# A change to a kernel

A Trainium2 kernel in raw Bass. Each change is traced through the code before it is run; then its result is given, and at the end why.

## The inputs

From the reference program:

~~~python
kernel_name = 'mk_metaformer_d1_conv_nchw128_r4_4e395d'
_drawn_inputs = setup_inputs
def setup_inputs(seed: int=0):
    np.random.seed(seed)
    _w = jnp.asarray
    def _rec_inputs():
        import jax
        import jax.numpy as jnp
        _gk = jax.random.key(seed)
        x = -7.109e-05 + 0.9999 * jax.random.normal(jax.random.fold_in(_gk, 1), (8, 32, 64, 64), jnp.float32)
        return x
    x = _rec_inputs()
    def _L0_conv_setup():
        import jax, jax.numpy as jnp
        import numpy as np
        HEADS = 4
        WS = 8
        EPS = 1e-06
        key = jax.random.key(seed)
        k1, k2, k3 = jax.random.split(key, 3)
        B, C, H, W = (8, 32, 64, 64)
        x = jax.random.normal(k1, (B, C, H, W), dtype=jnp.float32)
        norm_w = jnp.ones((C,), dtype=jnp.float32)
        norm_b = jnp.zeros((C,), dtype=jnp.float32)
        qkv_w = jax.random.normal(k2, (3 * C, C), dtype=jnp.float32) * C ** (-0.5)
        qkv_b = jnp.zeros((3 * C,), dtype=jnp.float32)
        proj_w = jax.random.normal(k3, (C, C), dtype=jnp.float32) * C ** (-0.5)
        proj_b = jnp.zeros((C,), dtype=jnp.float32)
        return {'x': x, 'norm_w': norm_w, 'norm_b': norm_b, 'qkv_w': qkv_w, 'qkv_b': qkv_b, 'proj_w': proj_w, 'proj_b': proj_b}
    _L0_conv_all = _L0_conv_setup()
    _L0_conv_in = {k: v for k, v in _L0_conv_all.items() if k in ('norm_w', 'norm_b', 'qkv_w', 'qkv_b', 'proj_w', 'proj_b')}
    del _L0_conv_all
    def _L0_ffn_setup():
        import jax, jax.numpy as jnp
        import numpy as np
        B, N, D, C, E, K = (8, 2048, 32, 32, 8, 2)
        key = jax.random.key(seed)
        k0, k1, k2 = jax.random.split(key, 3)
        x = jax.random.normal(k0, (B, N, D), dtype=jnp.float32)
        router_w = jax.random.normal(k1, (D, E), dtype=jnp.float32) * 0.05
        router_b = jnp.zeros((E,), dtype=jnp.float32)
        expert_w = jax.random.normal(k2, (E, D, C), dtype=jnp.float32) * (1.0 / np.sqrt(D))
        expert_b = jnp.zeros((E, C), dtype=jnp.float32)
        return {'x': x, 'router_w': router_w, 'router_b': router_b, 'expert_w': expert_w, 'expert_b': expert_b}
    _L0_ffn_all = _L0_ffn_setup()
    _L0_ffn_in = {k: v for k, v in _L0_ffn_all.items() if k in ('router_w', 'router_b', 'expert_w', 'expert_b')}
    del _L0_ffn_all
    return {'x': x, 'L0_conv_norm_w': _L0_conv_in['norm_w'], 'L0_conv_norm_b': _L0_conv_in['norm_b'], 'L0_conv_qkv_w': _L0_conv_in['qkv_w'], 'L0_conv_qkv_b': _L0_conv_in['qkv_b'], 'L0_conv_proj_w': _L0_conv_in['proj_w'], 'L0_conv_proj_b': _L0_conv_in['proj_b'], 'L0_ffn_router_w': _L0_ffn_in['router_w'], 'L0_ffn_router_b': _L0_ffn_in['router_b'], 'L0_ffn_expert_w': _L0_ffn_in['expert_w'], 'L0_ffn_expert_b': _L0_ffn_in['expert_b']}
def setup_inputs(seed=0):
    import zlib
    import numpy as np
    out = dict(_drawn_inputs(seed))
    spreads = {'L0_conv_norm_w': (1.0, 0.2),
     'L0_conv_norm_b': (0.0, 0.1),
     'L0_conv_qkv_b': (0.0, 0.1),
     'L0_conv_proj_b': (0.0, 0.1),
     'L0_ffn_router_b': (0.0, 0.1),
     'L0_ffn_expert_b': (0.0, 0.1)}
    factors = {}
    for name, (base, spread) in spreads.items():
        noise = np.random.default_rng([zlib.crc32(name.encode()), seed]).standard_normal(out[name].shape)
        drawn = base * np.exp(spread * noise) if base else spread * noise
        out[name] = jnp.asarray(drawn.astype(out[name].dtype))
    for name, factor in factors.items():
        out[name] = (out[name] * factor).astype(out[name].dtype)
    return out
~~~

## The kernel

This version passes the check below. Parts that the changes do not touch are left out, as marked.

~~~python
from contextlib import ExitStack
import concourse.bass as bass
from concourse import mybir
B, C, H, W = 8, 32, 64, 64
HEADS, WS, E = 4, 8, 8
D = C // HEADS
TOK = WS * WS
NW = W // WS
P = 128
IMG = P // C
GROUPS = B // IMG
CHUNK = WS * W
BANDS = H // WS
CHUNKS = GROUPS * BANDS
QUAD = 4
QUADS = CHUNKS // QUAD
PAIRS = IMG // 2
HALVES = HEADS // 2
SPLITS, SLOTS = 3, 4
# ... lines 20 to 33 left out
def metaformer_block(nc, io):
    x_v = io["x"].rearrange("(g b) c y x -> g (b c) (y x)", b=IMG)
    out_v = io["out"].rearrange("(g b) c (n y) x -> (b c) g n (y x)", b=IMG, y=WS)
    with ExitStack() as ctx:
        def sb(name, shape, dt=F32):
            return ctx.enter_context(nc.sbuf_tensor(name, shape, dt))
        def sem(name):
            return ctx.enter_context(nc.semaphore(name))
# ... lines 42 to 47 left out
        x_rep = stage[:, :].rearrange("p (s b n) -> p s b n", s=SLOTS, b=IMG)
        centred = x_win
# ... lines 50 to 53 left out
        v_cols = sb("v_cols", [P, 2, NW * IMG * HALVES, 2, 2, D])
        v_flat = v_cols[:].rearrange("p u g b n d -> p (u g b n d)")
# ... lines 56 to 62 stand in the diff
        mean_flat = sb("mean_flat", [P, PIECES * (C + 1)])
        mean_pieces = [mean_flat[:, r * C:r * C + C] for r in range(PIECES)]
# ... lines 65 to 77 left out
        gate_copy = [q_sb, k_sb]
# ... lines 79 to 83 left out
        gate_parts = sb("gate_parts", [P, SPLITS + 1, CHUNK], BF16)
# ... lines 85 to 87 left out
        const, at = {}, 0
# ... lines 89 to 106 left out
        psum = ctx.enter_context(nc.psum_tensor("psum", [P, 8, 512], F32))
        bank = [psum[:, i, :] for i in range(8)]
        SHARED, OUT_BANK, TURN_BANKS = 0, 1, (6, 7)
        score_banks = psum[:, 2:6, :]
        x_loaded = [sem(f"x_loaded{q}") for q in range(QUADS)]
# ... lines 112 to 121 left out
        ln1, ln2 = norm_sems("ln1"), norm_sems("ln2")
# ... lines 123 to 141 left out
        score_ps = sem("score_ps")
        max_done = sem("max_done")
        shifted_done = sem("shifted_done")
# ... lines 145 to 147 left out
        o_turned = sem("o_turned")
# ... lines 149 to 151 left out
        proj_ps = sem("proj_ps")
        proj_kept = sem("proj_kept")
# ... lines 154 to 160 stand in the diff
        rep_ps = sem("rep_ps")
        rep_done = sem("rep_done")
# ... lines 163 to 166 left out
        gate_ps = sem("gate_ps")
        scaled_done = sem("scaled_done")
        gate_copied = sem("gate_copied")
        pool_scaled = sem("pool_scaled")
        y_step = sem("y_step")
        summed = sem("summed")
# ... lines 173 to 182 stand in the diff
        def wide(k):
            return small[:, k, :].unsqueeze(2).to_broadcast([P, CHUNK // E, E])
        def g(t):
            return t.rearrange("p (g e) -> p g e", e=E)
        class Gates:
            def __init__(self, quad):
                at = [x_win[:, (quad * QUAD + k) * CHUNK:(quad * QUAD + k + 1) * CHUNK] for k in range(QUAD)]
                self.logit, self.b = at[0], at[0]
# ... lines 191 to 205 stand in the diff
        def _(sp):
            per = BANDS // QUAD
            start = CHUNK
            sp.dma_start(stage[:, 0:start], x_v[0, :, 0:start]).then_inc(x_start_loaded, 16)
            for q in range(QUADS):
                skip = start if q == 0 else 0
                sp.dma_start(stage[:, q * QUAD * CHUNK + skip:(q + 1) * QUAD * CHUNK],
# ... lines 213 to 219 stand in the diff
                                 gate_parts[32 * j:32 * j + 32, :, :]).then_inc(gates_in[j], 16)
            def repeat_tokens(c):
# ... lines 222 to 238 stand in the diff
                    repeat_tokens(c + 3)
                if c % QUAD == 2 and c // QUAD + 1 < QUADS:
                    move_gates(c // QUAD + 1)
                sp.wait_ge(summed, c + 1)
                sp.dma_start(out_v[:, c // BANDS, c % BANDS, :], out_sb[:, c % 2, :]).then_inc(stored[c % 2], 16)
            for u in range(2):
                sp.wait_ge(stored[u], CHUNKS // 2 * 16)
        @block.gpsimd
        def _(pool):
# ... lines 248 to 264 left out
            def divide(n, hf):
                pool.wait_ge(o_recip, n * 2 + (hf + 1))
                t = o_tok[:, hf, :, :]
                for p in range(PAIRS):
                    last = pool.tensor_tensor(
# ... lines 270 to 272 left out
                        .to_broadcast([P, 8, 2, D]), ALU.mult)
                last.then_inc(o_normed, 1)
            def residual(n):
                pool.wait_ge(proj_kept, n + 1 + X2)
                at = slice(n * CHUNK, n * CHUNK + CHUNK)
                pool.tensor_tensor(act_all[:, at], proj_sb[:, :], x_win[:, at], ALU.add).then_inc(x2_done, 1)
# ... lines 279 to 282 left out
                pool.wait_ge(first_half, firsts[0])
            def equal(out, a, b):
# ... lines 285 to 291 stand in the diff
                elif n in (6, 14):
                    one = pool.tensor_tensor(g(w.b), g(w.a), rank8, ALU.mult)
                elif n == 8:
                    one = equal(g(w.mask1), g(w.b), wide(best_rank))
                elif n == 9:
                    follow(pool.tensor_scalar(w.rest, w.mask1, FAR, None, ALU.mult))
                    one = pool.tensor_tensor(w.rest, w.rest, w.logit_t, ALU.add)
                elif n == 11:
                    one = pool.tensor_tensor(small[:, near, :], small[:, second, :], small[:, best, :], ALU.subtract)
                elif n == 12:
                    one = pool.tensor_tensor(small[:, gap, :], small[:, near, :], small[:, rden, :], ALU.mult)
                elif n == 13:
                    one = equal(g(w.a), g(w.rest), wide(second))
                elif n == 16:
                    one = equal(g(w.mask2), g(w.b), wide(second_rank))
                elif n == 21:
                    one = pool.tensor_tensor(g(w.a), g(w.mask1), wide(p_best), ALU.mult)
                elif n == 22:
                    one = pool.tensor_tensor(g(w.b), g(w.mask2), wide(p_second), ALU.mult)
                elif n == 23:
# ... lines 312 to 324 stand in the diff
                    if 0 <= k < 4:
                        for n in EARLY_STEPS[k][part]:
                            gates(quad, n)
            divide(0, 0)
            for m in range(1, CHUNKS):
                early(m, 0)
                divide(m - 1, 1)
                early(m, 1)
                divide(m, 0)
                residual(m - 1)
            divide(CHUNKS - 1, 1)
# ... lines 336 to 352 stand in the diff
                        early(CHUNKS, 1)
# ... lines 354 to 360 stand in the diff
        def centre(pe, sems, quad, j, source, half=None, banks=(0, 1)):
            c = quad * QUAD + j
            if half != 1:
                pe.wait_ge(sems["squared"], c + (1 + XC - len(banks)))
            one = nc.tensor.matmul(bank[banks[j % len(banks)]][:, cols(half)], const["c_centre"][:, :], source(c, half),
                                   start=True, stop=True)
            if half != 0:
                one.then_inc(sems["centred_ps"], 1)
        def variances(pe, sems, quad, at=2):
            pe.wait_ge(sems["std_ready"], quad + ONE)
            pe.wait_ge(sems["squared"], quad * QUAD + (QUAD + XC))
# ... lines 372 to 376 left out
        CENTRE_BANKS, VAR_BANK = (0, 1, 2), 7
        def first_squares(quad, j):
            return (squares if quad % 2 == 0 else probs)[:, j, :]
        def piece_variances(pe, quad):
            pe.wait_ge(ln1["std_ready"], quad + ONE)
            pe.wait_ge(ln1["squared"], quad * QUAD + (QUAD + XC))
# ... lines 383 to 387 left out
            last.then_inc(ln1["var_ps"], 1)
        def piece_spread(pe, quad):
            pe.wait_ge(ln1["rstd_ready"], quad + (1 + ONE))
            pe.wait_ge(ln1["normed"], quad * QUAD + NORMED)
            for r in range(PIECES):
                for j in range(QUAD):
# ... lines 394 to 396 left out
                    if r == PIECES - 1:
                        one.then_inc(ln1["rstd_ps"], 1)
        def square(act, sems, quad, j, target, banks=(0, 1)):
            c = quad * QUAD + j
            centred = bank[banks[j % len(banks)]]
            act.wait_ge(sems["centred_ps"], c + 1)
            nc.scalar.activation(target[:, bass.ds(c * CHUNK, CHUNK)], centred[:, :], ACT.Copy)
            if j == 0:
                act.wait_ge(sems["var_ps"], quad + ONE)
            nc.scalar.activation(squares[:, j, :], centred[:, :], ACT.Square).then_inc(sems["squared"], 1)
        def first_square(act, quad, j):
            c = quad * QUAD + j
            bank_at = bank[CENTRE_BANKS[c % 3]]
            act.wait_ge(ln1["centred_ps"], c + 1)
            nc.scalar.activation(act_all[:, bass.ds(c * CHUNK, CHUNK)], bank_at[:, :], ACT.Copy)
            if j == 0 and quad >= 2:
                act.wait_ge(ln1["var_ps"], quad - 1 + ONE)
            nc.scalar.activation(first_squares(quad, j), bank_at[:, :], ACT.Square).then_inc(ln1["squared"], 1)
        def deviations(act, sems, quad, eps, at=VAR_BANK):
            act.wait_ge(sems["var_ps"], quad + (1 + ONE))
            act.wait_ge(sems["rstd_ready"], quad + ONE)
            nc.scalar.activation(std[:, 0:PIECE], bank[at][:, 0:PIECE], ACT.Sqrt, bias=eps
                                 ).then_inc(sems["std_ready"], 1)
        def normalise(dve, sems, quad, j, target, banks):
            c = quad * QUAD + j
            at = bass.ds(c * CHUNK, CHUNK)
            dve.wait_ge(sems["rstd_ps"], c + (1 + ONE))
            nc.vector.tensor_tensor(target[:, at], target[:, at], bank[banks[j % len(banks)]][:, :],
                                    ALU.mult).then_inc(sems["normed"], 1)
        @block.tensor
        def _(pe):
# ... lines 428 to 440 left out
            def first_centre(quad, js):
                for j in js:
# ... lines 443 to 447 left out
                    if c >= 3:
                        pe.wait_ge(ln1["squared"], c - 2 + XC)
                    nc.tensor.matmul(bank[CENTRE_BANKS[c % 3]][:, :], const["c_centre"][:, :], natural(c, None),
                                     start=True, stop=True).then_inc(ln1["centred_ps"], 1)
# ... lines 452 to 463 left out
            def queries(m):
                pe.wait_ge(x_cur_ready, m + 1)
                pe.wait_ge(proj_kept, m + 1)
                nc.tensor.matmul(bank[0][:, :], const["c_wq"][:, :], x_cur[:, :],
                                 start=True, stop=True).then_inc(q_ps, 1)
# ... lines 469 to 472 left out
            def values(m):
                pe.wait_ge(k_done, m + 1)
                after_early(m - 1)
                for w in range(NW):
                    for hl in range(2):
                        last = nc.tensor.matmul(bank[SHARED][64 * hl:64 * hl + 64, w * 64:w * 64 + 64],
                                                x_cur[:, w * TOK:w * TOK + TOK], const["c_wv"][:, hl, :],
                                                start=True, stop=True)
                last.then_inc(v_ps, 1)
            def scores(m, u, hf):
# ... lines 483 to 485 left out
                pe.wait_ge(shifted_done, m * 4 + hf * 2)
# ... lines 487 to 494 left out
                last.then_inc(score_ps, 1)
            def turn(n, v):
                if v % 2 == 0:
                    pe.wait_ge(shifted_done, n * 4 + (v // 2 + 1))
# ... lines 499 to 505 left out
            def weigh(n, u, v):
# ... lines 507 to 509 left out
                if v % 4 == 0:
                    pe.wait_ge(o_turned, n * 2 + hf)
# ... lines 512 to 522 left out
            def project(n, at=SHARED):
                pe.wait_ge(o_back, n * 2 + 2)
                nc.tensor.matmul(bank[at][:, :], const["c_wp"][:, :], o_chan[:, :],
                                 start=True, stop=True).then_inc(proj_ps, 1)
            def tokens(c, half):
                at = cols(half)
                return act_all[:, bass.ds(c * CHUNK + at.start, at.stop - at.start)]
            def chunk(m, u, first=False, final=False):
                before = (m - 1, 1 - u)
                for hf in range(2):
# ... lines 533 to 535 left out
                        at, back = before, NW
                    behind = not (first and hf == 0)
# ... lines 538 to 552 stand in the diff
                        weigh(*at, back - 2)
# ... lines 554 to 559 stand in the diff
                        pe.wait_ge(regroup_ready, 2)
                        nc.tensor.matmul(bank[SHARED][:, 0:2 * P], regroup[:, :], sel_sum[:, :], start=True, stop=True)
                        nc.tensor.matmul(bank[SHARED][:, 2 * P:2 * P + 2 * C], const["c_centre"][:, :],
# ... lines 563 to 569 left out
            def router(quad, at=SHARED):
                pe.wait_ge(ln2["squared"], quad * QUAD + (QUAD + XC))
                for j in range(QUAD):
                    cols_at = (quad * QUAD + j) * CHUNK
                    last = nc.tensor.matmul(bank[at][32 * j:32 * j + 32, :], const["c_router"][:, 0, 0:C],
                                            centred[:, cols_at:cols_at + CHUNK], start=True, stop=True)
                last.then_inc(logits_ps, 1)
            def early_norm(m):
                quad, k = (m - 2) // 6, (m - 2) % 6
                if 0 <= quad < EARLY:
                    pe.wait_ge(k_done, m + 2)
                    if k < QUAD:
                        pe.wait_ge(x2_done, quad * QUAD + k + 1 + X2)
# ... lines 583 to 587 left out
            def after_early(m):
                quad, k = (m - 2) // 6, (m - 2) % 6
                if 0 <= quad < EARLY:
                    if k < QUAD:
                        pe.wait_ge(ln2["squared"], quad * QUAD + k + 1 + XC)
                    elif k == QUAD:
                        pe.wait_ge(ln2["std_ready"], quad + 1 + ONE)
# ... lines 595 to 609 left out
            def replicate(c, first_bank):
                for b in range(2):
                    rows = slice(32 * b, 32 * b + 32)
                    last = nc.tensor.matmul(bank[first_bank + b][:, :], centre_rep[rows, :],
                                            act_all[rows, c * CHUNK:c * CHUNK + CHUNK], start=True, stop=True)
                last.then_inc(rep_ps, 1)
            def gate_pair(c, eh, pair):
                if pair == 0:
                    wait_past(pe, gate_copied, c * 2 + eh)
                    wait_past(pe, scaled_done, c * 4 + (2 * eh - 1))
                else:
                    wait_past(pe, scaled_done, c * 4 + 2 * eh)
# ... lines 622 to 626 left out
                last.then_inc(gate_ps, 1)
            def experts(c, eh):
                pe.wait_ge(scaled_done, c * 4 + (2 * eh + 2))
                pe.wait_ge(pool_scaled, c * 2 + (eh + 1))
                for b in range(IMG):
                    last = nc.tensor.matmul(bank[6 + c % 2][32 * b:32 * b + 32, :], we_centred[:, eh, :],
                                            scaled[eh][:, b, :], start=False, stop=(eh == 1),
                                            skip_group_check=True)
# ... lines 635 to 658 stand in the diff
                    else:
                        variances(pe, ln2, quad, at=0)
                        router(quad, at=1)
            turn(CHUNKS - 1, NW - 2)
# ... lines 663 to 677 stand in the diff
                        pe.wait_ge(gates_in[c % QUAD], c // QUAD * 16 + 16)
                    gate_pair(c, eh, 0)
                    gate_pair(c, eh, 1)
# ... lines 681 to 686 stand in the diff
                        bias(c)
            experts(CHUNKS - 1, 1)
        @block.scalar
        def _(act):
            for sems in (ln1, ln2):
                act.sem_inc(sems["squared"], XC)
                act.sem_inc(sems["std_ready"], ONE)
            act.sem_inc(exp_done, EXP)
            act.sem_inc(proj_kept, X2)
# ... lines 696 to 701 left out
            nc.scalar.activation(std[:, 0:3], const["c_eps"][:, :], ACT.Sqrt)
            for quad in range(QUADS):
# ... lines 704 to 715 left out
            def copy_queries(m, u):
                act.wait_ge(q_ps, m + 1)
                nc.scalar.activation(q_two[:, u, :], bank[0][:, :], ACT.Identity, bias=qb_scaled[:, 0:1],
                                     scale=SCALE).then_inc(q_done, 1)
# ... lines 720 to 724 left out
            def mask_keys(m, u, h):
                if h == 0:
                    act.wait_ge(k_done, m + 1)
                one = nc.scalar.activation(k_head[:, u, h, :], k_sb[:, :], ACT.Copy,
# ... lines 729 to 731 left out
            def copy_values(m, u):
                act.wait_ge(v_ps, m + 1)
                for hl in range(2):
                    nc.scalar.activation(v_cols[64 * hl:64 * hl + 64, u, :, hl, 0, :],
                                         bank[SHARED][64 * hl:64 * hl + 64, :].rearrange("p (g d) -> p g d", d=D),
                                         ACT.Copy).then_inc(v_done, 1)
            def exps(n, w):
                act.wait_ge(turned_ps, n * NW + (w + 1 + TURNED))
                nc.scalar.activation(probs[:, w % 4, :], bank[TURN_BANKS[w % 2]][:, :], ACT.Exp).then_inc(exp_done, 1)
            def keep_projection(n):
                act.wait_ge(proj_ps, n + 1 + ONE)
                act.wait_ge(x2_done, n + X2)
                nc.scalar.activation(proj_sb[:, :], bank[SHARED][:, :], ACT.Identity, bias=proj_bias[:, 0:1]
# ... lines 745 to 770 stand in the diff
                    if k < QUAD:
                        square(act, ln2, quad, k, centred, banks=(SHARED,))
# ... lines 773 to 776 left out
            def early_gates(m, hf):
                for quad in range(EARLY):
                    k = m - (6 * quad + 8)
                    if (k, hf) == (1, 1):
                        gate_exps(quad)
# ... lines 782 to 788 stand in the diff
                    behind = not (first and hf == 0)
                    if hf == 0 and not final:
# ... lines 791 to 804 stand in the diff
                    if hf == 0 and not final:
                        mask_keys(m + 1, 1 - u, 0)
                    elif not final:
                        mask_keys(m + 1, 1 - u, 3)
                    exps(m, 4 * hf + 1)
                    if hf == 1 and not first:
# ... lines 811 to 813 left out
                    if hf == 0 and not final:
# ... lines 815 to 819 left out
            deviations(act, ln1, QUADS - 1, const["c_eps"][:, 0:1])
            act.wait_ge(x_win_ready, CHUNKS)
            copy_queries(0, 0)
# ... lines 823 to 826 left out
            copy_values(0, 0)
            instance_deviation(1)
            chunk(0, 0, first=True)
            for m in range(1, CHUNKS):
                chunk(m, m % 2, final=(m == CHUNKS - 1))
            def copy_gates(c, eh):
                act.wait_ge(gate_ps, c * 4 + (2 * eh + 1))
# ... lines 834 to 855 stand in the diff
                        if n == 0:
                            gate_exps(due)
                        else:
                            gate_copies(due, n)
                    if (c, eh) == (0, 0):
                        early_gates(CHUNKS, 1)
                    if (c, eh) == (0, 1):
                        early_gates(CHUNKS + 1, 0)
# ... lines 864 to 878 stand in the diff
                dve.wait_ge(ln1["normed"], c + (1 + NORMED))
                nc.vector.bn_stats(stats[:, bass.ds(c, 1), :].rearrange("p a s -> p (a s)"),
# ... lines 881 to 885 left out
            def instance_affine(g):
# ... lines 887 to 889 left out
                nc.vector.tensor_scalar(inst[:, 2, g:g + 1], inst[:, 1, g:g + 1], const["c_nw"][:, 0:1], None,
                                        ALU.mult).then_inc(inst_step, 1)
                dve.wait_ge(inst_step, g * 4 + 3)
                nc.vector.tensor_tensor(inst[:, 3, g:g + 1], moments[:, g, 0:1], inst[:, 2, g:g + 1],
                                        ALU.mult).then_inc(inst_step, 1)
# ... lines 895 to 897 left out
                nc.vector.tensor_scalar(inst_t[:, at], inst[:, 3, g:g + 1].to_broadcast([P, BANDS]),
                                        -1.0, const["c_nb"][:, 0:1], ALU.mult, ALU.add).then_inc(affine_ready, 1)
# ... lines 900 to 902 left out
            def reciprocals_first(quad):
                dve.wait_ge(ln1["std_ready"], quad + (1 + ONE))
                nc.vector.reciprocal(rstd_first[:, quad, :], std[:, 0:PIECE]).then_inc(ln1["rstd_ready"], 1)
            def constants():
# ... lines 907 to 916 left out
                nc.vector.tensor_copy(spread_pieces[:, :, :].rearrange("p (a r) n -> p a (r n)", a=2),
                                      psum[:, 3:5, :]).then_inc(spread_ready, 1)
# ... lines 919 to 952 left out
            def shift(m, hf, pp):
                unit = hf * 2 + pp
                dve.wait_ge(score_ps, m * 2 + (hf + 1))
# ... lines 956 to 960 left out
                nc.vector.tensor_tensor(shifted_unit[:, unit % 2, :, :, :], t,
                                        m_t.unsqueeze(3).to_broadcast([P, IMG, HEADS, TOK]),
                                        ALU.add).then_inc(shifted_done, 1)
            def divide(n, hf):
                dve.wait_ge(pv_ps, n * NW + (4 * hf + 4))
                t = o_tok[:, hf, :, :]
                nc.vector.transpose(t.rearrange("p g c -> p (g c)"), bank[OUT_BANK][:, :]).then_inc(o_turned, 1)
                dve.wait_ge(o_turned, n * 2 + (hf + 1))
                nc.vector.reciprocal(o_rden[:, hf, :], t.rearrange("p g (b n d) -> p (g b) n d", b=2, n=2)[:, :, 1, 0]
                                     ).then_inc(o_recip, 1)
            def turn_back(n, hf):
                dve.wait_ge(o_normed, n * 2 + (hf + 1))
                dve.wait_ge(proj_ps, n + ONE)
                nc.vector.transpose(o_chan[:, hf * 256:hf * 256 + 256],
                                    o_norm[:, hf, :, :].rearrange("p g c -> p (g c)")).then_inc(o_back, 1)
            def residual(n, bank_at=0):
                dve.wait_ge(proj_ps, n + 1 + ONE)
                at = bass.ds(n * CHUNK, CHUNK)
                nc.vector.scalar_tensor_tensor(out=act_all[:, at], in0=bank[bank_at][:, :], scalar=proj_bias[:, 0:1],
# ... lines 980 to 986 stand in the diff
                    one = v.transpose(w.std_t, std_two[:, quad % 2, :])
                elif n == 1:
                    one = v.reciprocal(small[:, rden, :], g(w.std_t)[:, :, 0])
                elif n == 2:
                    dve.wait_ge(raw_done, quad + 1)
                    one = v.scalar_tensor_tensor(out=w.logit, in0=std_two[:, quad % 2, :], scalar=const["c_rb"][:, 0:1],
                                                 in1=raw_logits[:, :], op0=ALU.mult, op1=ALU.add)
# ... lines 994 to 1012 left out
                elif n == 13:
                    one = v.tensor_tensor(g(w.a), g(w.rest), wide(second), ALU.is_equal)
# ... lines 1015 to 1023 left out
                elif n == 19:
                    one = v.tensor_tensor(small[:, p_best, :], small[:, near, :], small[:, rden, :], ALU.mult)
                elif n == 20:
                    one = v.tensor_tensor(small[:, p_second, :], small[:, e_gap, :], small[:, p_best, :], ALU.mult)
                elif n == 21:
                    one = v.tensor_tensor(g(w.a), g(w.mask1), wide(p_best), ALU.mult)
                elif n == 23:
# ... lines 1031 to 1037 stand in the diff
                for quad in range(EARLY):
                    for n in EARLY_STEPS.get((m - 6 * quad, hook), ()):
                        gates(quad, n)
            def chunk(m, first=False):
                for hf in range(2):
                    shift(m, hf, 0)
                    if not first:
                        turn_back(m - 1, hf)
                    shift(m, hf, 1)
                    if hf == 0 and first:
                        instance_affine(1)
                        selectors()
                    if hf == 0 and not first:
                        divide(m - 1, 1)
                        early(m, 1)
                    if hf == 1:
                        divide(m, 0)
                        if first:
                            dve.wait_ge(gate_sel_ps, 1)
                            nc.vector.tensor_copy(we_centred[:, :, :].rearrange("p a n -> p (a n)"),
                                                  bank[SHARED][:, 2 * P:2 * P + 2 * C])
                            nc.vector.tensor_copy(gate_sel[:, :], bank[SHARED][:, 0:2 * P]).then_inc(gate_sel_ready, 1)
                        early(m, 8)
            chunk(0, first=True)
            for m in range(1, CHUNKS):
                chunk(m)
            def combine(c):
                dve.wait_ge(y_step, c * 2 + 2)
                wait_past(dve, stored[c % 2], c // 2 * 16)
                nc.vector.tensor_tensor(
                    out_sb[:, c % 2, :].rearrange("p (y win x) -> p win y x", win=NW, y=WS),
                    bank[6 + c % 2][:, :].rearrange("p (win y x) -> p win y x", win=NW, y=WS),
# ... lines 1070 to 1103 stand in the diff
    f = np.float32
    eye = np.eye(IMG, dtype=f)
    w = {k[len("L0_"):]: np.asarray(v) for k, v in i.items() if k != "x"}
    qkv = w["conv_qkv_w"].reshape(3, C, C)
    qkv_b = w["conv_qkv_b"].reshape(3, C)
# ... lines 1109 to 1115 left out
    wv = np.zeros((IMG, C, 2, IMG, HALVES, D), f)
    for b in range(IMG):
        wv[b, :, :, b] = qkv[2].T.reshape(C, HALVES, 2, D).transpose(0, 2, 1, 3)
    eb = np.zeros((QUAD, IMG, E, QUAD, IMG, C), f)
# ... lines 1120 to 1168 left out
~~~

## The check

Each version is built for the chip and then run in the instruction-level simulator with its race detector on. The run must end, and the outputs must be finite and agree with the reference within bounds. A version can fail by a data race, a semaphore race, a deadlock, NaN or inf, wrong values, a read of memory that it has not written, or a refusal by the build. The simulator fills memory that was never written with NaN and refuses most reads of bytes that still belong to an earlier tile.

## Change 1, to the kernel above

~~~diff
--- before.py
+++ after.py
@@ -56,7 +56,8 @@
         squares = sb("squares", [P, QUAD, CHUNK])
         probs = sb("probs", [P, 4, CHUNK])
         scaled = [shifted, probs]
-        std = sb("std", [P, CHUNK])
+        std_pair = sb("std_pair", [P, 2, CHUNK])
+        std = std_pair[:, 0, :]
         std_two = sb("std_two", [P, 2, CHUNK])
         raw_logits = sb("raw_logits", [P, CHUNK])
         rstd_first = sb("rstd_first", [P, QUADS, PIECE])
@@ -154,7 +155,7 @@
         x2_done = sem("x2_done")
         first_half = sem("first_half")
         logits_ps = sem("logits_ps")
-        gate_step = sem("gate_step")
+        gate_step = [sem(f"gate_step{q}") for q in range(QUADS)]
         gate_exp = sem("gate_exp")
         gates_in = [sem(f"gates_in{j}") for j in range(QUAD)]
         reps_in = [sem(f"reps_in{k}") for k in range(SLOTS)]
@@ -173,10 +174,18 @@
         stored = [sem(f"stored{u}") for u in range(2)]
         XC, NORMED, X2, TURNED, EXP, ONE = 2, 4, 3, 2, 2, 1
         GATE_OPS = 30
-        ACT_STEPS = (25, 27)
-        POOL_STEPS = (6, 14, 22, 26, 28, 29)
         EARLY = 2
         REP_FIRST = 2
+        def slot(c):
+            return (c + 1) % SLOTS
+        def repeated(c):
+            first = 4 * IMG if slot(c) in (slot(0), slot(1)) else 8
+            return 16 * (first + c // SLOTS * 8)
+        def wait_tokens(engine, c, images):
+            if c < REP_FIRST or images == 2:
+                engine.wait_ge(reps_in[slot(c)], repeated(c))
+            if c >= REP_FIRST:
+                engine.wait_ge(rep_done, (c - REP_FIRST) * 2 + images)
         def wait_past(engine, s, n):
             if n > 0:
                 engine.wait_ge(s, n)
@@ -191,15 +200,15 @@
                 self.logit_t, self.mask2 = at[1], at[1]
                 self.a, self.sum = at[2], at[2]
                 self.mask1 = at[3]
-                self.std_t, self.rest = std[:, :], std[:, :]
+                self.std_t, self.rest = std_pair[:, quad % 2, :], std_pair[:, quad % 2, :]
         spaces = [Gates(quad) for quad in range(QUADS)]
         best, second, best_rank, second_rank, gap, e_gap, total, p_best, p_second, rden, near = range(11)
         rank8 = const["c_rank"][:, :].unsqueeze(1).to_broadcast([P, CHUNK // E, E])
         def late_half(quad, h):
-            return 2 * QUAD * (quad - EARLY) + 6 + h
+            return 2 * QUAD * (quad - EARLY) + 4 + h
         LATE_POOL = [[] for _ in range(2 * CHUNKS)]
         for quad in range(EARLY, QUADS):
-            for h, n in ((1, 6), (3, 14), (5, 22), (7, 26), (8, 28), (8, 29)):
+            for h, n in ((1, 6), (4, 14), (6, 22), (7, 23), (8, 26), (8, 27), (9, 29)):
                 LATE_POOL[late_half(quad, h)] += [(quad, n)]
         block = ctx.enter_context(nc.Block())
         @block.sync
@@ -213,7 +222,7 @@
                              x_v[q // per, :, (q % per) * QUAD * CHUNK + skip:(q % per + 1) * QUAD * CHUNK]
                              ).then_inc(x_loaded[q], 16)
             def move_gates(quad):
-                sp.wait_ge(gate_step, quad * GATE_OPS + (GATE_OPS - 1 + ONE))
+                sp.wait_ge(gate_step[quad], (GATE_OPS - 1 + ONE))
                 for j in range(QUAD):
                     at = (quad % 2 * QUAD + j) * CHUNK
                     sp.dma_start(gate_rows[:, at:at + CHUNK],
@@ -222,17 +231,17 @@
                 sp.wait_ge(x2_done, c + 1 + X2)
                 if c >= SLOTS:
                     sp.wait_ge(y_step, (c - SLOTS) * 2 + 2)
-                elif c >= 2:
-                    sp.wait_ge(score_ps, (CHUNKS - SLOTS + c) * 2 + 2)
-                for b in range(2, IMG):
+                elif c >= 1:
+                    sp.wait_ge(score_ps, min(CHUNKS - 2 + c, CHUNKS) * 2)
+                for b in range(0 if c < REP_FIRST else 2, IMG):
                     for e in range(4):
-                        sp.dma_start(x_rep[C * e:C * e + C, c % SLOTS, b, :],
+                        sp.dma_start(x_rep[C * e:C * e + C, slot(c), b, :],
                                      act_all[C * b:C * b + C, c * CHUNK:c * CHUNK + CHUNK]
-                                     ).then_inc(reps_in[c % SLOTS], 16)
-            for c in range(2):
-                repeat_tokens(c)
+                                     ).then_inc(reps_in[slot(c)], 16)
+            repeat_tokens(0)
             sp.wait_ge(filled, 4)
             move_gates(0)
+            repeat_tokens(1)
             repeat_tokens(2)
             for c in range(CHUNKS):
                 if c + 3 < CHUNKS:
@@ -285,7 +294,7 @@
                 follow(pool.tensor_tensor(out, a, b, ALU.subtract))
                 return pool.tensor_scalar(out, out, 0.0, None, ALU.is_equal)
             def gates(quad, n):
-                pool.wait_ge(gate_step, quad * GATE_OPS + (n + ONE))
+                pool.wait_ge(gate_step[quad], (n + ONE))
                 w = spaces[quad]
                 if n == 5:
                     one = equal(g(w.a), g(w.logit_t), wide(best))
@@ -312,13 +321,13 @@
                     one = pool.tensor_tensor(w.sum, w.a, w.b, ALU.add)
                 elif n == 26:
                     one = pool.tensor_tensor(w.a, w.rest, gate_parts[:, 0, :], ALU.subtract)
-                elif n == 28:
+                elif n == 29:
                     one = pool.tensor_tensor(gate_parts[:, 2, :], w.a, gate_parts[:, 1, :], ALU.subtract)
                 else:
                     one = pool.tensor_tensor(gate_f32[:, quad % 2 * CHUNK:(quad % 2 + 1) * CHUNK], w.rest,
                                              std_two[:, quad % 2, :], ALU.mult)
-                one.then_inc(gate_step, 1)
-            EARLY_STEPS = (((5, 6), (8, 9)), ((11, 12, 13, 14), (16,)), ((21, 22, 23), (26,)), ((28, 29), ()))
+                one.then_inc(gate_step[quad], 1)
+            EARLY_STEPS = (((5, 6), (8, 9)), ((11, 12, 13, 14), (16,)), ((21, 22, 23), (26, 27)), ((29,), ()))
             def early(m, part):
                 for quad in range(EARLY):
                     k = m - (6 * quad + 8)
@@ -336,17 +345,17 @@
             early(CHUNKS, 0)
             def scale(c, eh):
                 if eh == 0:
-                    pool.wait_ge(rep_done, c * 2 + 1)
+                    wait_tokens(pool, c, 1)
                 pool.wait_ge(gate_copied, c * 2 + (eh + 1))
                 wait_past(pool, y_step, c * 2 + eh - 1)
-                pool.tensor_tensor(scaled[eh][:, 0, :], x_rep[:, c % SLOTS, 0, :], gate_copy[eh][:, :],
+                pool.tensor_tensor(scaled[eh][:, 0, :], x_rep[:, slot(c), 0, :], gate_copy[eh][:, :],
                                    ALU.mult).then_inc(pool_scaled, 1)
             for c in range(CHUNKS):
                 for eh in range(2):
                     h = 2 * c + eh
                     late = [(q, n) for q, n in LATE_POOL[h]]
                     for quad, n in late:
-                        if n in (14, 22):
+                        if n == 23:
                             gates(quad, n)
                     scale(c, eh)
                     if h == 0:
@@ -354,7 +363,7 @@
                     if h == 1:
                         early(CHUNKS + 1, 0)
                     for quad, n in late:
-                        if n not in (14, 22):
+                        if n != 23:
                             gates(quad, n)
         def cols(half):
             return slice(0, CHUNK) if half is None else slice(half * CHUNK // 2, (half + 1) * CHUNK // 2)
@@ -538,15 +547,20 @@
                     if behind:
                         turn(at[0], back - 2)
                         weigh(*at, back - 4)
-                    if not final:
-                        if hf == 0:
-                            queries(m + 1)
-                        else:
-                            values(m + 1)
+                    if final and hf == 0:
+                        pe.wait_ge(proj_kept, m + 1)
+                        pe.wait_ge(x2_done, EARLY * QUAD + 2 + X2)
+                        centre(pe, ln2, EARLY, 0, tokens, banks=(SHARED,))
+                    elif hf == 0:
+                        queries(m + 1)
+                    elif not final:
+                        values(m + 1)
                     if behind:
                         turn(at[0], back - 1)
                         weigh(*at, back - 3)
-                    if hf == 0 and not final:
+                    if final and hf == 0:
+                        centre(pe, ln2, EARLY, 1, tokens, banks=(SHARED,))
+                    elif hf == 0:
                         keys(m + 1)
                     turn(m, 4 * hf)
                     if behind:
@@ -554,6 +568,8 @@
                     if hf == 1 and not first:
                         if not final:
                             pe.wait_ge(v_done, m * 2 + 4)
+                        else:
+                            pe.wait_ge(ln2["squared"], EARLY * QUAD + 2 + XC)
                         project(m - 1)
                     if hf == 1 and first:
                         pe.wait_ge(v_done, m * 2 + 4)
@@ -635,24 +651,31 @@
                 last.then_inc(y_step, 1)
             def bias(c):
                 wait_past(pe, summed, c - 1)
+                if c == 1:
+                    pe.wait_ge(x2_done, CHUNKS + X2)
                 quad = c // QUAD
-                pe.wait_ge(gate_step, quad * GATE_OPS + (GATE_OPS + ONE))
+                pe.wait_ge(gate_step[quad], (GATE_OPS + ONE))
                 nc.tensor.matmul(bank[6 + c % 2][:, :], const["c_eb"][:, c % QUAD, :],
                                  gate_f32[:, quad % 2 * CHUNK:(quad % 2 + 1) * CHUNK],
                                  start=True, stop=False, skip_group_check=True)
             def side(c, eh):
-                quad, k, ahead = c // QUAD + 2, c % QUAD, c + REP_FIRST
+                quad, k, ahead = (c + 1) // QUAD + EARLY, (c + 1) % QUAD, c + REP_FIRST
                 if eh == 0 and ahead < CHUNKS:
-                    pe.wait_ge(x2_done, CHUNKS + X2)
-                    if quad < QUADS:
-                        if 1 <= k <= 2:
+                    if k == 0:
+                        quad, k = quad - 1, QUAD
+                    if c == 0:
+                        pe.wait_ge(o_turned, CHUNKS * 2)
+                    elif quad < QUADS:
+                        if k <= 2:
                             pe.wait_ge(ln2["squared"], quad * QUAD + 2 * k + XC)
                         elif k == 3:
                             pe.wait_ge(ln2["std_ready"], quad + (1 + ONE))
                             pe.wait_ge(raw_done, quad + 1)
                     replicate(ahead, 0)
                 if eh == 1 and quad < QUADS and k < 3:
-                    pe.wait_ge(rep_done, ahead * 2 + 2)
+                    if c == 0:
+                        pe.wait_ge(x2_done, CHUNKS - 1 + X2)
+                    pe.wait_ge(rep_done, c * 2 + 2)
                     if k < 2:
                         centre(pe, ln2, quad, 2 * k, tokens)
                         centre(pe, ln2, quad, 2 * k + 1, tokens)
@@ -663,15 +686,11 @@
             weigh(CHUNKS - 1, 1, NW - 4)
             turn(CHUNKS - 1, NW - 1)
             weigh(CHUNKS - 1, 1, NW - 3)
-            pe.wait_ge(shifted_done, CHUNKS * 4)
-            replicate(0, 2)
-            replicate(1, 4)
             weigh(CHUNKS - 1, 1, NW - 2)
             weigh(CHUNKS - 1, 1, NW - 1)
-            project(CHUNKS - 1, at=OUT_BANK)
+            pe.wait_ge(shifted_done, CHUNKS * 4)
             pe.wait_ge(proj_kept, CHUNKS - 1 + X2)
             pe.wait_ge(exp_done, CHUNKS * NW + EXP)
-            pe.wait_ge(rep_done, REP_FIRST * 2)
             for c in range(CHUNKS):
                 for eh in range(2):
                     if eh == 0:
@@ -681,6 +700,8 @@
                     side(c, eh)
                     if eh == 1:
                         experts(c, 0)
+                        if c == 0:
+                            project(CHUNKS - 1, at=TURN_BANKS[1])
                     else:
                         if c >= 1:
                             experts(c - 1, 1)
@@ -745,26 +766,28 @@
                                      ).then_inc(proj_kept, 1)
             def token_deviations(quad):
                 act.wait_ge(ln2["var_ps"], quad + (1 + ONE))
-                wait_past(act, gate_step, (quad - 1) * GATE_OPS + ONE if quad >= 2 else 0)
+                if quad >= 2:
+                    act.wait_ge(gate_step[quad - 2], GATE_OPS + ONE)
                 nc.scalar.activation(std_two[:, quad % 2, :], bank[SHARED][:, :], ACT.Sqrt,
                                      bias=const["c_eps"][:, 1:2]).then_inc(ln2["std_ready"], 1)
             def gate_exps(quad):
-                act.wait_ge(gate_step, quad * GATE_OPS + (13 + ONE))
+                act.wait_ge(gate_step[quad], (13 + ONE))
                 nc.scalar.activation(small[:, e_gap, :], small[:, gap, :], ACT.Exp).then_inc(gate_exp, 1)
             def keep_logits(quad, at=SHARED):
                 act.wait_ge(logits_ps, quad + 1)
-                wait_past(act, gate_step, (quad - 1) * GATE_OPS + (3 + ONE) if quad >= 1 else 0)
+                if quad >= 1:
+                    act.wait_ge(gate_step[quad - 1], 3 + ONE)
                 nc.scalar.activation(raw_logits[:, :], bank[at][:, :], ACT.Copy).then_inc(raw_done, 1)
             def gate_copies(quad, step):
-                act.wait_ge(gate_step, quad * GATE_OPS + (step + ONE))
+                act.wait_ge(gate_step[quad], (step + ONE))
                 if step == 25 and quad > 0:
                     for j in range(QUAD):
                         act.wait_ge(gates_in[j], quad * 16)
                 if step == 25:
                     one = nc.scalar.activation(gate_parts[:, 0, :], spaces[quad].rest, ACT.Copy)
-                if step == 27:
+                if step == 28:
                     one = nc.scalar.activation(gate_parts[:, 1, :], spaces[quad].a, ACT.Copy)
-                one.then_inc(gate_step, 1)
+                one.then_inc(gate_step[quad], 1)
             def early_norm(m):
                 quad, k = (m - 2) // 6, (m - 2) % 6
                 if 0 <= quad < EARLY:
@@ -782,7 +805,7 @@
                     if (k, hf) == (2, 1):
                         gate_copies(quad, 25)
                     if (k, hf) == (3, 0):
-                        gate_copies(quad, 27)
+                        gate_copies(quad, 28)
             def chunk(m, u, first=False, final=False):
                 for hf in range(2):
                     n, back = (m, 4) if hf == 1 else (m - 1, NW)
@@ -791,14 +814,17 @@
                         current(m + 1)
                     if behind:
                         exps(n, back - 2)
-                    if not final:
-                        if hf == 0:
-                            copy_queries(m + 1, 1 - u)
-                        else:
-                            copy_values(m + 1, 1 - u)
+                    if final and hf == 0:
+                        square(act, ln2, EARLY, 0, centred, banks=(SHARED,))
+                    elif hf == 0:
+                        copy_queries(m + 1, 1 - u)
+                    elif not final:
+                        copy_values(m + 1, 1 - u)
                     if behind:
                         exps(n, back - 1)
-                    if hf == 0 and not final:
+                    if final and hf == 0:
+                        square(act, ln2, EARLY, 1, centred, banks=(SHARED,))
+                    elif hf == 0:
                         copy_keys(m + 1)
                     early_gates(m, hf)
                     exps(m, 4 * hf)
@@ -834,22 +860,20 @@
                 wait_past(act, pool_scaled, c * 2 + eh - 1)
                 nc.scalar.activation(gate_copy[eh][:, :], bank[2][:, :], ACT.Copy).then_inc(gate_copied, 1)
             def keep_tokens(c, first_bank):
-                act.wait_ge(rep_ps, c + 1)
+                act.wait_ge(rep_ps, c + 1 - REP_FIRST)
                 wait_past(act, y_step, (c - SLOTS) * 2 + 2)
                 for b in range(2):
-                    nc.scalar.activation(x_rep[:, c % SLOTS, b, :], bank[first_bank + b][:, :], ACT.Copy
+                    nc.scalar.activation(x_rep[:, slot(c), b, :], bank[first_bank + b][:, :], ACT.Copy
                                          ).then_inc(rep_done, 1)
             exps(CHUNKS - 1, NW - 2)
             exps(CHUNKS - 1, NW - 1)
-            keep_tokens(0, 2)
-            keep_tokens(1, 4)
             late_act = {}
             for quad in range(EARLY, QUADS):
-                for h, n in ((3, 0), (6, 25), (8, 27)):
+                for h, n in ((4, 0), (8, 25), (9, 28)):
                     late_act[late_half(quad, h)] = (quad, n)
             for c in range(CHUNKS):
                 for eh in range(2):
-                    quad, h = c // QUAD + EARLY, c % QUAD * 2 + eh
+                    quad, k = (c + 1) // QUAD + EARLY, (c + 1) % QUAD
                     copy_gates(c, eh)
                     if c * 2 + eh in late_act:
                         due, n = late_act[c * 2 + eh]
@@ -864,15 +888,15 @@
                     if eh == 0 and c + REP_FIRST < CHUNKS:
                         keep_tokens(c + REP_FIRST, 0)
                     if eh == 1 and quad < QUADS:
-                        if h < QUAD:
-                            square(act, ln2, quad, h - 1, centred)
-                            square(act, ln2, quad, h, centred)
-                        elif h == 5:
+                        if k < 2:
+                            square(act, ln2, quad, 2 * k, centred)
+                            square(act, ln2, quad, 2 * k + 1, centred)
+                        elif k == 2:
                             token_deviations(quad)
                             keep_logits(quad, at=1)
         @block.vector
         def _(dve):
-            for s, k in ((ln1["normed"], NORMED), (x2_done, X2), (gate_step, ONE),
+            for s, k in ((ln1["normed"], NORMED), (x2_done, X2), *((one, ONE) for one in gate_step),
                          (ln1["rstd_ready"], ONE)):
                 dve.sem_inc(s, k)
             def statistics(c):
@@ -980,7 +1004,7 @@
                                                in1=x_win[:, at], op0=ALU.add, op1=ALU.add).then_inc(x2_done, 1)
             v = nc.vector
             def gates(quad, n):
-                dve.wait_ge(gate_step, quad * GATE_OPS + (n + ONE))
+                dve.wait_ge(gate_step[quad], (n + ONE))
                 w = spaces[quad]
                 if n == 0:
                     dve.wait_ge(ln2["std_ready"], quad + (1 + ONE))
@@ -1031,7 +1055,7 @@
                     one = v.tensor_tensor(w.sum, w.a, w.b, ALU.add)
                 elif n == 24:
                     one = v.transpose(w.rest, w.sum)
-                one.then_inc(gate_step, 1)
+                one.then_inc(gate_step[quad], 1)
             EARLY_STEPS = {(6, 8): (0, 1), (7, 8): (2, 3, 4), (8, 1): (7,), (8, 8): (10,), (9, 1): (15,),
                            (9, 8): (17, 18, 19, 20), (10, 1): (24,)}
             def early(m, hook):
@@ -1070,34 +1094,33 @@
                     act_all[:, c * CHUNK:c * CHUNK + CHUNK].rearrange("p (win y x) -> p win y x", win=NW, y=WS),
                     ALU.add).then_inc(summed, 1)
             divide(CHUNKS - 1, 1)
-            turn_back(CHUNKS - 1, 0)
-            turn_back(CHUNKS - 1, 1)
-            dve.wait_ge(x2_done, CHUNKS - 1 + X2)
-            residual(CHUNKS - 1, bank_at=OUT_BANK)
-            SLOT_STEPS = ((0, 1), (2, 3), (4, 5), (7,), (8,), (9, 10), (11, 12, 13), (), (15, 16),
-                          (17, 18, 19, 20), (21,), (), (23, 24), (), (), ())
-            def steps(c, slot):
-                quad, at = (c - 3) // QUAD + EARLY, (c - 3) % QUAD * 4 + slot
+            HALF_STEPS = ((0, 1, 2), (3, 4, 5), (7, 8), (9, 10, 11, 12), (13,), (15, 16), (17, 18, 19, 20, 21), (24,))
+            def steps(c, eh):
+                quad, at = (c - 2) // QUAD + EARLY, (c - 2) % QUAD * 2 + eh
                 if EARLY <= quad < QUADS:
-                    for n in SLOT_STEPS[at]:
+                    for n in HALF_STEPS[at]:
                         gates(quad, n)
             for c in range(CHUNKS):
-                dve.wait_ge(rep_done, c * 2 + 2)
-                dve.wait_ge(reps_in[c % SLOTS], (c // SLOTS + 1) * 8 * 16)
+                wait_tokens(dve, c, 2)
                 for eh in range(2):
                     wait_past(dve, y_step, c * 2 + eh - 1)
                     dve.wait_ge(gate_ps, c * 4 + (2 * eh + 1))
-                    nc.vector.tensor_tensor(scaled[eh][:, 1, :], x_rep[:, c % SLOTS, 1, :], bank[3][:, :],
+                    nc.vector.tensor_tensor(scaled[eh][:, 1, :], x_rep[:, slot(c), 1, :], bank[3][:, :],
+                                            ALU.mult).then_inc(scaled_done, 1)
+                    dve.wait_ge(gate_ps, c * 4 + (2 * eh + 2))
+                    nc.vector.tensor_tensor(scaled[eh][:, 2:4, :], x_rep[:, slot(c), 2:4, :], psum[:, 4:6, :],
                                             ALU.mult).then_inc(scaled_done, 1)
                     if (c, eh) == (0, 0):
-                        early(CHUNKS, 1)
-                    steps(c, 2 * eh)
-                    dve.wait_ge(gate_ps, c * 4 + (2 * eh + 2))
-                    nc.vector.tensor_tensor(scaled[eh][:, 2:4, :], x_rep[:, c % SLOTS, 2:4, :], psum[:, 4:6, :],
-                                            ALU.mult).then_inc(scaled_done, 1)
+                        turn_back(CHUNKS - 1, 0)
+                        turn_back(CHUNKS - 1, 1)
+                    if (c, eh) == (0, 1):
+                        dve.wait_ge(x2_done, CHUNKS - 1 + X2)
+                        residual(CHUNKS - 1, bank_at=TURN_BANKS[1])
                     if eh == 0 and c >= 1:
                         combine(c - 1)
-                    steps(c, 2 * eh + 1)
+                    if (c, eh) == (0, 0):
+                        early(CHUNKS, 1)
+                    steps(c, eh)
             combine(CHUNKS - 1)
 def _layout(i):
     import numpy as np
~~~

### Trace

1. The diff, in order.
- `std` becomes row 0 of `std_pair` [P, 2, 512]: 2 KiB more per partition.
- `gate_step` becomes one semaphore per quad.
- New names are `slot`, `repeated` and `wait_tokens`. `x_rep` slots rotate by one.
- `Gates.std_t`/`rest` alternate over `std_pair` by quad. `late_half` starts two halves earlier, and `LATE_POOL` changes.
- SP: `move_gates` waits on `gate_step[quad]`. `repeat_tokens` sends four images for c = 0, 1, and `repeat_tokens(1)` moves behind `move_gates(0)`.
- Pool: step 29 now writes `gate_parts[:, 2, :]`, and the `else` step (`gate_f32`) becomes 27.
- PE: two centres move into the final chunk, `side` is re-indexed, `project(15)` goes to bank 7, and `replicate(0/1)` is removed.
- ACT: step 27 becomes 28, squares are added in the final chunk, and `keep_tokens(0/1)` is removed.
- DVE: the lists become `HALF_STEPS`. The last `turn_back` and `residual` move into c = 0.

2. Is each gate step issued once per quad? For quads 0 and 1:
- DVE has 0,1,2,3,4,7,10,15,17,18,19,20,24.
- Pool has 5,6,8,9,11,12,13,14,16,21,22,23,26,27,29.
- ACT has 25,28.

That makes 13 + 15 + 2 = 30. For quads 2 and 3:
- DVE has 0–5, 7–13, 15–21 and 24, which is 21.
- Pool has 6,14,22,23,26,27,29, which is 7.
- ACT has 25,28.

That is 30 again, so the chain has no gap. `gate_exps` waits 14 and runs beside step 13, as before.

3. Do the late steps wait on each other in a circle? For quad 2 `late_half` is 4 + h.
- DVE runs halves 4 to 11: (0,1,2), (3,4,5), (7,8), (9..12), (13), (15,16), (17..21), (24).
- Pool runs 6 at half 5, 14 at 8, 22 at 10, 23 before the scale of half 11, 26 and 27 at 12, and 29 at 13.
- ACT runs `gate_exps` at 8, 25 at 12 and 28 at 13.

Each consumer sits in the same half as its producer or a later one. At half 11, Pool's 23 needs 22 from half 10, and DVE's 24 needs that 23 after DVE has issued its scaling. `bias(8)` is at half 16, so this order ends.

4. What does each tail step write now? After the initial `ONE`, step n waits for n + 1 and leaves n + 2. The tail is:
- 25 (ACT): `gate_parts[:, 0, :]`, value 27 after.
- 26 (Pool): `w.a`, value 28.
- 27 (Pool): `gate_f32`, value 29.
- 28 (ACT): `gate_parts[:, 1, :]`, value 30.
- 29 (Pool): `elif n == 29: one = pool.tensor_tensor(gate_parts[:, 2, :], w.a, gate_parts[:, 1, :], ALU.subtract)`, value 31.

5. Does `move_gates` wait for the last of these? It has `sp.wait_ge(gate_step[quad], (GATE_OPS - 1 + ONE))`, which is 30 - 1 + 1 = 30. The value 30 is reached when step 28 ends. Before the change step 28 was the writer of `gate_parts[:, 2, :]`, and step 29 was `gate_f32`, which the DMA does not read. Now the third part is written by step 29. Step 29's own wait is `pool.wait_ge(gate_step[quad], (n + ONE))`, also 30. So the increment that releases Pool's write releases the DMAs as well.

6. Does the DMA read those bytes? Its source is `gate_parts[32 * j:32 * j + 32, :, :]`, with all four planes in the middle dimension. Plane 2 of partitions 0–127 is read over j = 0..3, and Pool writes exactly that plane.

7. Could another wait on SP close it? For quad 0, SP passes `repeat_tokens(0)` (`x2_done` >= 4, which is chunk 0's residual) and `sp.wait_ge(filled, 4)`, then goes straight to `move_gates(0)`. Neither follows step 29 of quad 0. Pool issues 29 in `early(11, 0)`, and ACT issues 28 in chunk 11, hf 0. SP by then is most likely parked at value 30. No semaphore leads from step 29 to the DMA, nor from the DMA to step 29. `gates_in` guards only step 25 of the next quad and the reads of `gate_rows`. The Trainium skill's overview page says the engines run in parallel and meet only through semaphores. The pair is therefore unordered on every schedule.

8. Quad 1: `move_gates(1)` comes at c = 2, after `summed` >= 2. `bias(0)` waits 31 on `gate_step[0]` only, so it does not order quad 1's step 29 ahead of that DMA. Pool's own program order may do so indirectly, since step 29 of quad 1 is in `early(17, 0)`, before later scales. For quad 2, step 29 sits at half 13 and `move_gates(2)` waits 30 after `summed` >= 6, so the gap opens again.

9. Is anything met before chunk 11? `repeat_tokens(0)` writes slot 1, all four images, once `x2_done` is 4. The former code wrote only images 2 and 3 of slot 1 at that point. What shares the bytes of images 0 and 1 is in left-out lines, so that stays open. For c = 1, 2, 3 the `score_ps` waits are min(15,16)*2 = 30, 32 and 32.

10. `repeated`: slots 1 and 2 receive 16 DMAs first, so c = 0 and 1 wait 256, and c = 4 waits 16*(16+8) = 384. Slots 3 and 0 wait 128 for c = 2 and 3, then 256 for c = 6. `rep_done` for c = 2 is 1 and then 2. These counts match the increments.

11. Bank 7 for `project(15)`: PE has waited for `exp_done` at CHUNKS*NW + EXP, so both turn banks are drained. It follows `experts(0, 0)`, whose `scaled_done` >= 2 precedes DVE's `turn_back` calls, which feed `o_back`. `bias(1)` reopens bank 7 only at `x2_done` >= 19, that is, after the residual's read. Banks 0 and 1 at `side(0, 0)` are covered by `proj_kept` >= 18 and by `o_turned` >= 32. Nothing here sticks.

12. Weighing: the renumbered tail swapped what steps 28 and 29 mean, while the SP threshold of 30 stayed. The read of plane 2 in `move_gates(0)` is unordered against Pool's write, which holds on every schedule. If the DMA won, the third gate part would be stale or unwritten, but the race itself is met first. The slot 1 aliasing, if it were a fault, would fall in the same class. The forecast is a data race on `gate_parts[:, 2, :]`.

Verdict before the run: it fails with a data race (chance of passing: 4 in 100).

### Result

The version failed with a data race.

~~~text
RaceCondition: Single-core race (core 0)
WRITE(gate_parts) without proper synchronization with prior op READ(gate_parts) that updates gates_in0 to 16, but this WRITE only waited on gates_in0 >= 0. The prior op is SDMA packets on HWDGE queue of SP (qSPDynamicHW) engines 0,1,2,3,4,5,6,7,8,9,10,11,12,13,14,15 (#21 on engine 0).
Prior Instruction I-76 :  SP DMACopy wait:S[gate_step0]>=30 out=[dt.bfloat16@gate_rows_set:[[4096, 128], [1, 1], [1, 512]]] in=[dt.bfloat16@gate_parts_set:[[2048, 32], [512, 4], [1, 512]]] queue=qSPDynamicHW mode=Copy oob_is_err=True cce_op=AluOpType.bypass single_packet=False ant_dge_precooked=False  update:S[gates_in0]+=16
Current Instruction I-489 :  PL TensorTensor wait:S[gate_step0]>=30 out=[dt.bfloat16@gate_parts_set+1024:[[2048, 128], [1, 512]]] in=[dt.float32@x_win_set+1024:[[8192, 128], [1, 512]], dt.bfloat16@gate_parts_set+512:[[2048, 128], [1, 512]]] op=AluOpType.subtract  update:S[gate_step0]++1
~~~

## Trying a fix

Steps 5 and 7 found it: I-76 is the DMA of `move_gates(0)`, I-489 is Pool's step 29, and both wait for `gate_step0` >= 30. The repair must make the DMAs wait for 31, the count that step 29's own increment completes.

~~~diff
--- before.py
+++ after.py
@@ -223,5 +223,5 @@
                              ).then_inc(x_loaded[q], 16)
             def move_gates(quad):
-                sp.wait_ge(gate_step[quad], (GATE_OPS - 1 + ONE))
+                sp.wait_ge(gate_step[quad], (GATE_OPS + ONE))
                 for j in range(QUAD):
                     at = (quad % 2 * QUAD + j) * CHUNK
~~~

Each quad ends at 1 + 30 = 31, so the DMAs of all four quads now follow the write of plane 2. The later wait closes no circle: quad 2's step 29 follows `scale(6, 1)`, images 2 and 3 of whose chunk SP sent at c = 3, and no earlier store waits for it. The risk is a fault hidden behind the first, likeliest images 0 and 1 of slot 1, whose earlier use rests on left-out lines. Passing is the likelier outcome. Chance of passing: 82 in 100.

The patched version failed with a data race.

~~~text
PsumBankConflict: PSUM bank conflict (core 0): PE WRITE(psum) and the earlier Activation READ(psum) both use PSUM bank 0, partitions 0-31, and nothing orders them: the earlier instruction is Activation instruction #342 and engine PE is only synchronized with Activation instructions through #340. Two engines may not access one 2048-byte PSUM bank within the same 32-partition quadrant at the same time, reads included and whether or not their bytes overlap (here partitions 0-127 on Activation and 0-127 on PE): the bank is one single-ported RAM per partition and the hardware does not arbitrate. On trn2 the NEFF runs to completion and NRT reports TRAINIUM_NC_ERROR_TYPE_PSUM_COLLISION (NRT_EXEC_COMPLETED_WITH_ERR, code 1004), a colliding read can return corrupted data and a colliding Activation or DVE write is mostly dropped; measured for every pairing of a PE write, an Activation read or write and a DVE read or write in one block, clean across quadrants and across banks. Order the two with a semaphore wait, or put them on different banks. (neuron-cc's scheduler fences such pairs, in a pas
~~~

### A second try, on top of the first

The first fault is gone and another shows: PE writes bank 0 while Activation's #342 may still read it. The message is cut and names neither line. The likely pair is change 1's first centre in the final chunk and `keep_projection(13)`. `proj_kept` starts at X2 = 3, so `keep_projection(n)` leaves n + 4. In chunk 15 the last projection in bank 0 is `project(13)`, and its copy leaves 17. The new `pe.wait_ge(proj_kept, m + 1)` asks for 16, which `keep_projection(12)` already gave. The displaced `queries(m + 1)` waited for m + 2, because its parameter is one larger; the wait was copied without that shift. The repair must supply 17 before the first centre. The second centre and `project(14)` already follow the squares through `squared` >= 11 and 12.

~~~diff
--- before.py
+++ after.py
@@ -549,5 +549,5 @@
                         weigh(*at, back - 4)
                     if final and hf == 0:
-                        pe.wait_ge(proj_kept, m + 1)
+                        pe.wait_ge(proj_kept, m + 2)
                         pe.wait_ge(x2_done, EARLY * QUAD + 2 + X2)
                         centre(pe, ln2, EARLY, 0, tokens, banks=(SHARED,))
~~~

With m = 15 the wait becomes 17, the count that the copy out of bank 0 leaves, so the centre's write follows that read. No circle arises: `project(13)` was issued in chunk 14, and its copy needs only `x2_done` >= 16, from `residual(12)`. The tail is the remaining risk: `side` and `project(15)` have counts that agree on paper, and the early refill of slot 1 shares bytes set in left-out lines. Passing is likelier than not. Chance of passing: 77 in 100.

The patched version passed the check.

The last run agrees with the second try's pairing, which was marked likely: with the wait at 17 the bank conflict is gone. The call of `keep_projection` stands in left-out lines and the message names no line, so that #342 is this copy is inferred from the counts. `project(13)` is the last projection into bank 0 before the first centre, not the last in chunk 15, where `project(14)` follows. Each wait orders one pair that change 1 had left unordered, and the rest of change 1 stands. The doubt about slot 1, which rested on left-out lines, raised no report. The patched version was not run on a chip.

## Why change 1 failed

The first deciding rule is that a read must be ordered after the last write of the bytes it reads, so a wait that guards it must count that write or something ordered after it. The count comes from the code's arithmetic: step n leaves n + 2. Before the change 30 was enough, because step 28 wrote plane 2 and step 29 wrote `gate_f32`, which the copy does not read. A chip would be harmed too: engines meet only through semaphores, as the Trainium skill's overview states, so the copy could read plane 2 before step 29 has written it.

The second fault has its own rule: accesses of two engines to the same PSUM bank and 32-partition quadrant, reads included, must be ordered, so here PE's write must come after Activation's read. The Trainium skill's PSUM page says that the hardware does not arbitrate such accesses. Before the change the final chunk skipped `queries(m + 1)` and `keys(m + 1)`, so its next write to `SHARED` was `project(m - 1)`. The new `centre` writes there earlier, and nothing left in place covered it.

The trace in hindsight. The forecast was right, by the true cause. Steps 4 to 7 decided it.

Step 9 is false in "wrote only images 2 and 3 of slot 1 at that point": at `x2_done` >= 4 the former code wrote slot 0 (`c % SLOTS`, c = 0), and slot 1 came with c = 1 at 5.

Step 12 is false in "swapped what steps 28 and 29 mean": plane 1 moved from 27 to 28, plane 2 from 28 to 29, and `gate_f32` from 29 to 27.

Step 1 listed the two new centres, but no later step tested the `proj_kept` wait of 16. That wait was the second fault, which the first one hid. Step 7's "most likely parked" was a guess. Step 9's doubt about shared bytes rested on left-out lines. The patched version keeps the early refill of slot 1 and passed, so the check found no fault there.

To carry over. When steps of a counted chain are renumbered, recompute for each consumer's threshold which step now writes last the bytes it reads. When a new PSUM write is put in, find the last earlier access by another engine to the same bank and quadrants, and check that a wait orders the write after it; where the wait is taken from another call, recount it with the index that call receives.
